# A change to a kernel

A Trainium2 kernel in raw Bass. Each change is traced through the code before it is run; then its result is given, and at the end why.

## The inputs

From the reference program:

~~~python
kernel_name = 'mk_xattn_ffn_d2_seqx_r4_0e161b'
~~~

The reference program's inputs, by name, type and shape:

~~~text
x: float32 [16, 128, 256]
ctx_1024: float32 [16, 128, 256]
mask_Bx1x1xS2_ik0: int32 [16, 1, 1, 128]
L0_xattn_Wq: float32 [256, 256]
L0_xattn_bq: float32 [256]
L0_xattn_Wk: float32 [256, 256]
L0_xattn_bk: float32 [256]
L0_xattn_Wv: float32 [256, 256]
L0_xattn_bv: float32 [256]
L0_xattn_gamma: float32 [256]
L0_xattn_beta: float32 [256]
L0_ffn_Wr: float32 [8, 256]
L0_ffn_br: float32 [8]
L0_ffn_Wl1: float32 [8, 256, 1024]
L0_ffn_bl1: float32 [8, 1024]
L0_ffn_Wl2: float32 [8, 512, 256]
L0_ffn_bl2: float32 [8, 256]
L0_ffn_biases_N: float32 [8]
L1_xattn_Wq: float32 [256, 1024]
L1_xattn_Wk: float32 [256, 1024]
L1_xattn_Wv: float32 [256, 1024]
L1_xattn_Wk_ip: float32 [256, 1024]
L1_xattn_Wv_ip: float32 [256, 1024]
L1_xattn_Wk_ap: float32 [256, 1024]
L1_xattn_Wv_ap: float32 [256, 1024]
L1_xattn_Wo: float32 [1024, 256]
L1_xattn_bo: float32 [256]
L1_xattn_rel_k: float32 [33, 64]
L1_xattn_rel_v: float32 [33, 64]
L1_xattn_alpha: float32 []
L1_xattn_beta: float32 []
L1_ffn_w1: float32 [1024, 256]
L1_ffn_conv_w: float32 [1024, 1, 3]
L1_ffn_conv_b: float32 [1024]
L1_ffn_w2: float32 [256, 1024]
~~~

## The kernel

This version passes the check below. Parts that the changes do not touch are left out, as marked.

~~~python
from contextlib import ExitStack
import itertools
import numpy as np
import concourse.bass as bass
from concourse import mybir
F32 = mybir.dt.float32
BF16 = mybir.dt.bfloat16
I32 = mybir.dt.int32
U32 = mybir.dt.uint32
ALU = mybir.AluOpType
ACT = mybir.ActivationFunctionType
X = mybir.AxisListType.X
P = 128
# ... lines 14 to 88 left out
def layer0(nc, t, shared):
    with ExitStack() as ctx:
        early, used = shared["early"], [0]
        def sb(name, shape, dt=F32):
            n = int(np.prod(shape[1:]))
            if dt != F32 or used[0] + n > early.shape[1]:
                return ctx.enter_context(nc.sbuf_tensor(name, shape, dt))
            a = early[:, used[0]:used[0] + n]
            used[0] += n
            if len(shape) == 3:
                a = a.rearrange("p (a b) -> p a b", a=shape[1])
            if len(shape) == 4:
                a = a.rearrange("p (a b c) -> p a b c", a=shape[1], b=shape[2])
            return a
# ... lines 103 to 111 left out
        ident, before, ones = cst("ident"), cst("before"), cst("ones")
# ... lines 113 to 178 left out
        S = [ps(f"a_S{j}", [P, MT0, P]) for j in range(HPT)]
# ... lines 180 to 297 left out
        def _(pool):
            nc.gpsimd.memset(zeros[:, :], 0.0).then_inc(s_setup, 1)
            nc.gpsimd.memset(shared["mhalf"][:, :], -0.5).then_inc(s_setup, 1)
# ... lines 301 to 305 left out
            def inverse_std(link, eps, ready, done, b, k):
# ... lines 307 to 309 left out
                nc.gpsimd.tensor_tensor(rstd[:, k, 1:2], rstd[:, k, 0:1], shared["mhalf"][:, :], ALU.pow).then_inc(done, 1)
# ... lines 311 to 354 left out
        def _(act):
# ... lines 356 to 378 left out
            def exps(b, p, h):
                act.wait_ge(g["s_max"], 2 * b + h + 1)
                since(act, g["p_mm"], 4 * (b - 1))
                for u in range(HPT // 2):
                    j = h * (HPT // 2) + u
                    for m in range(MT0):
                        ins = nc.scalar.activation(soft[p][h][:, u, m, :], S[j][:, m, :], ACT.Exp, bias=top[:, j, m:m + 1])
# ... lines 386 to 398 left out
            def exp_scores(b):
                act.wait_ge(g["score"], b + 1)
                nc.scalar.activation(escore[:, bass.ds(b, 1), :].rearrange("p o e -> p (o e)"), score[:, :], ACT.Exp,
# ... lines 402 to 735 left out
                    rows = rows_scaled(b - 2)
                if lists:
                    best = choose_best(best)
                if behind:
                    rows_out(b - 2, i - 1, p, rows)
                if lists:
                    best = choose_index(best)
                if behind:
                    rows_stats(b - 2, p)
                if lists:
                    choose(b - 3, choose_hot(b - 3, best))
                if behind:
                    rows_normal(b - 2, i - 1, p)
                if lists:
                    row = list_rows(b - 3, list_counts(b - 3))
                    list_slots(b - 3, i - 2 + p, 1 - p, list_sums(b - 3, row))
            by_batch(steps)(dve)
            dve.wait_ge(g["slot"], NB)
            dve.wait_ge(g["prefix"], NB)
            fin(nc.vector.tensor_tensor(count[:, :], base[:, :], cst("list"), ALU.subtract))
            nc.vector.tensor_copy(count_i[:, :], count[:, :]).then_inc(s_count, 1)
            fin(nc.vector.tensor_tensor(cmp16[:, :, :], count[:, :].unsqueeze(2).to_broadcast([P, NE, NB]),
                                        cst("sizes").unsqueeze(1).to_broadcast([P, NE, NB]), ALU.is_gt))
            fin(nc.vector.tensor_reduce(ntile[:, :], cmp16[:, :, :], X, ALU.add))
            fin(nc.vector.tensor_tensor(cmp8[:, :, :], cst("upto").rearrange("p (a b) -> p a b", a=NE),
                                        ntile[:, :].unsqueeze(1).to_broadcast([P, NE, NE]), ALU.mult))
            fin(nc.vector.tensor_reduce(tile_end[:, :], cmp8[:, :, :], X, ALU.add))
            fin(nc.vector.tensor_tensor(tile_start[:, :], tile_end[:, :], ntile[:, :], ALU.subtract))
            fin(nc.vector.scalar_tensor_tensor(shift[:, :], tile_start[:, :], -float(P), cst("list"), ALU.mult, ALU.add))
            fin(nc.vector.tensor_scalar(last[:, :], tile_end[:, NE - 1:NE], -1.0, None, ALU.add))
            fin(nc.vector.tensor_scalar(tt[:, :], cst("tiles"), last[:, 0:1], None, ALU.min))
            fin(nc.vector.tensor_tensor(cmpt[:, :, :], tile_end[:, :].unsqueeze(1).to_broadcast([P, N_TILES, NE]),
                                        tt[:, :].unsqueeze(2).to_broadcast([P, N_TILES, NE]), ALU.is_le))
            fin(nc.vector.tensor_reduce(te[:, :], cmpt[:, :, :], X, ALU.add))
            nc.vector.tensor_copy(shared["tile_expert"][:, :], te[:, :])
            fin(nc.vector.tensor_tensor(cmpt[:, :, :], cst("expert").unsqueeze(1).to_broadcast([P, N_TILES, NE]),
                                        te[:, :].unsqueeze(2).to_broadcast([P, N_TILES, NE]), ALU.is_equal))
            fin(nc.vector.tensor_tensor(cmpt[:, :, :], cmpt[:, :, :], shift[:, :].unsqueeze(1).to_broadcast([P, N_TILES, NE]), ALU.mult))
            fin(nc.vector.tensor_reduce(tr[:, :], cmpt[:, :, :], X, ALU.add))
            fin(nc.vector.scalar_tensor_tensor(tr[:, :], tt[:, :], float(P), tr[:, :], ALU.mult, ALU.add))
            nc.vector.tensor_copy(shared["tile_row"][:, :], tr[:, :])
            fin.end()
            for n in range(EARLY_HALVES - 4, EARLY_HALVES - 2):
                k, _, rows, bank = text_part(n)
                dve.wait_ge(text_mm, n + 1)
                dve.wait_ge(shared["s_text_out"][k], 16 * (n // TEXT_BANKS))
                nc.vector.tensor_copy(rows, bank).then_inc(text_dv, 1)
def experts(nc, t, shared):
    with ExitStack() as ctx:
        def sb(name, shape, dt=F32):
            return ctx.enter_context(nc.sbuf_tensor(name, shape, dt))
        def ps(name, shape, dt=F32):
            return ctx.enter_context(nc.psum_tensor(name, shape, dt))
        def sem(name):
            shared["semaphores"].append(nc.alloc_semaphore(name=name))
            return shared["semaphores"][-1]
        a, z = CONST_AT["ident"]
        ident = shared["const"][:, a:z]
        w1, w2, b1, b2 = (shared[n] for n in ("w1", "w2", "b1", "b2"))
        tile_expert, tile_row = shared["tile_expert"], shared["tile_row"]
        rows = [sb(f"b_rows{p}", [P, D]) for p in range(2)]
        rowsT = [sb(f"b_rowsT{p}", [P, KD, P]) for p in range(2)]
        gate = [sb(f"b_gate{p}", [P, KH, P]) for p in range(2)]
        hidT = [sb(f"b_hidT{p}", [P, KH, P]) for p in range(2)]
        bias = [sb(f"b_bias{p}", [P, 2 * KH]) for p in range(2)]
# ... lines 801 to 806 stand in the diff
        tot = sb("b_tot", [P, NB])[:, :]
        G = [ps(f"b_G{p}", [P, KH, P]) for p in range(2)]
        U = [ps(f"b_U{p}", [P, KH, P]) for p in range(2)]
        RT = ps("b_RT", [P, KD, P])
        Y = ps("b_Y", [P, D])
        s_b2 = sem("b_bias")
        s_zero = sem("b_zero")
        l_combine = sem("bl_combine")
        s_clear = sem("b_clear")
        s_in = [sem(f"b_in{p}") for p in range(2)]
        s_out = [sem(f"b_out_{p}") for p in range(2)]
        names = "rt_mm rt_sb g_mm u_mm bias_sb w_gate w_up silu hid y_mm y_sb"
        g = {n: sem("b_" + n) for n in names.split()}
        LOOP_FIRST, LOOP_TILES = 2, N_TILES - 3 - 4
        assert LOOP_TILES == 2 * LAYER1_PARTS == 2 * NH
        def by_tile(steps):
            def run(eng):
                for n in range(4):
                    steps(n, n // 2, n % 2)
                with eng.Fori(LOOP_FIRST, LOOP_FIRST + LOOP_TILES // 2) as i:
                    for p in range(2):
                        steps(i * 2 + p, i, p)
                for n in range(2 * LOOP_FIRST + LOOP_TILES, N_TILES):
                    steps(n, n // 2, n % 2)
            return run
        def there(n):
            return not isinstance(n, int) or 0 <= n < N_TILES
        block = ctx.enter_context(nc.Block())
        @block.sync
        def _(sp):
            def load(n, p):
                at = tile_row[0:1, n:n + 1] if isinstance(n, int) else tile_row[0:1, bass.ds(n, 1)]
                row = sp.value_load(at, min_val=0, max_val=NE * ROWS_E - P)
                since(sp, g["rt_mm"], n - 1)
                sp.dma_start(rows[p][:, :], t["lists"][bass.ds(row, P)]).then_inc(s_in[p], 16)
            def store(n, p):
                sp.wait_ge(g["y_sb"], n + 1)
                sp.dma_start(t["expert_out"][bass.ds(n * P, P)], out[p][:, :]).then_inc(s_out[p], 16)
            def steps(n, i, p):
                load(n, p)
                if there(n - 3):
                    store(n - 3, 1 - p)
                if not isinstance(n, int):
                    if p == 0:
                        shared["load_layer1"](sp, i - LOOP_FIRST)
                    else:
                        clear(sp, i - LOOP_FIRST)
            def clear(eng, h):
                eng.wait_ge(s_zero, 1)
                for d in t["prob_rows"]:
                    eng.dma_start(d[:, bass.ds(h, 1), :].rearrange("p o n -> p (o n)"), zeros[:, :]).then_inc(s_clear, 16)
            by_tile(steps)(sp)
            for n in range(N_TILES - 3, N_TILES):
                store(n, n % 2)
            sp.wait_ge(s_out[0], 16 * ((N_TILES + 1) // 2))
            sp.wait_ge(s_out[1], 16 * (N_TILES // 2))
            sp.wait_ge(s_clear, 16 * NH * len(t["prob_rows"]))
        @block.gpsimd
        def _(pool):
            for out in shared["s_text_out"]:
                pool.wait_ge(out, 16 * EARLY_HALVES // TEXT_BANKS)
            nc.gpsimd.memset(zeros[:, :], 0.0).then_inc(s_zero, 1)
        @block.scalar
        def _(act):
            def rows_sb(n, i, p):
                act.wait_ge(g["rt_mm"], n + 1)
                since(act, g["u_mm"], n - 1)
                nc.scalar.activation(rowsT[p][:, :, :], RT[:, :, :], ACT.Copy).then_inc(g["rt_sb"], 1)
            def activate(n, p):
                since(act, g["hid"], n - 1)
                act.wait_ge(g["bias_sb"], n + 1)
                apart(act, g["g_mm"], n + 1)
# ... lines 879 to 884 stand in the diff
            rows_sb(1, 0, 1)
            def steps(n, i, p):
                if there(n + 2):
                    rows_sb(n + 2, i + 1, p)
                if there(n + 1):
                    activate(n + 1, 1 - p)
                if isinstance(n, int) and n == 3:
                    at = 0
                    for s, m in SHORT:
                        act.dma_start(shared["short"][:, at:at + KD * NB * m], t[f"short_ctxT{s}"]).then_inc(shared["s_short"], 16)
                        at += KD * NB * m
            by_tile(steps)(act)
        def expert_of(eng, n):
            at = tile_expert[0:1, n:n + 1] if isinstance(n, int) else tile_expert[0:1, bass.ds(n, 1)]
            return eng.value_load(at, min_val=0, max_val=NE - 1)
        @block.tensor
        def _(pe):
            pe.wait_ge(shared["s_experts"], shared["experts_ready"])
            def transposes(n, i, p):
                pe.wait_ge(s_in[p], 16 * (i + 1))
                since(pe, g["rt_sb"], n)
                for c in range(KD):
                    ins = nc.tensor.transpose(RT[:, c, :], rows[p][:, c * P:(c + 1) * P], ident)
                ins.then_inc(g["rt_mm"], 1)
            def first_products(n, p, dst, h, weights, free, done):
                pe.wait_ge(weights, n + 1)
                pe.wait_ge(g["rt_sb"], n + 1)
                since(pe, free, n - 1)
                for m in range(KH):
                    for c in range(KD):
                        ins = nc.tensor.matmul(dst[p][:, m, :], own[p][h][:, c, m * P:(m + 1) * P], rowsT[p][:, c, :],
                                               start=(c == 0), stop=(c == KD - 1))
                ins.then_inc(done, 1)
            def gates(n, p):
                first_products(n, p, G, 0, g["w_gate"], g["silu"], g["g_mm"])
            def ups(n, p):
                first_products(n, p, U, 1, g["w_up"], g["hid"], g["u_mm"])
            transposes(0, 0, 0)
            gates(0, 0)
            transposes(1, 0, 1)
            ups(0, 0)
            def steps(n, i, p):
                if there(n + 1):
                    gates(n + 1, 1 - p)
                if there(n + 2):
                    transposes(n + 2, i + 1, p)
                if there(n + 1):
                    ups(n + 1, 1 - p)
                e = expert_of(pe, n)
                pe.wait_ge(g["hid"], n + 1)
                since(pe, g["y_sb"], n)
                for k in range(KH):
                    w = w2[:, bass.ds(e, 1), k, :].rearrange("p o n -> p (o n)")
                    ins = nc.tensor.matmul(Y[:, :], hidT[p][:, k, :], w, start=(k == 0), stop=(k == KH - 1))
                ins.then_inc(g["y_mm"], 1)
            by_tile(steps)(pe)
        @block.vector
        def _(dve):
            dve.wait_ge(shared["s_experts"], shared["experts_ready"])
            def combine():
                lk = Link(dve, l_combine, 8)
                lk.begin(0)
                onehot, weights = shared["onehot"], shared["weights"]
                flat = onehot[:, :, :, :].rearrange("p b k e -> p (b k) e")
                lk.add(nc.vector.tensor_tensor(chances.rearrange("p (b k) e -> p b k e", b=NB), onehot[:, :, :, :],
# ... lines 950 to 1067 left out
class Front:
    def __init__(self, nc, t, shared, sb):
# ... lines 1070 to 1072 left out
        self.nc, self.t, self.mhalf = nc, t, shared["mhalf"]
# ... lines 1074 to 1090 left out
    def inverse_std(self, pool, b):
        nc, rstd, agg, lk = self.nc, self.rstd, self.agg, Link(pool, self.l_pool, 2)
        since(pool, self.g["xn"], b)
        apart(pool, self.g["var"], b + 1)
        lk.begin(b)
        lk(nc.gpsimd.tensor_scalar(rstd[:, 0:1], agg[:, 1:2], EPS, None, ALU.add))
        lk(nc.gpsimd.tensor_tensor(rstd[:, 1:2], rstd[:, 0:1], self.mhalf[:, :], ALU.pow))
        nc.gpsimd.tensor_scalar(rstd[:, 2:3], agg[:, 0:1], rstd[:, 1:2], -1.0, ALU.mult, ALU.mult).then_inc(self.g["rstd"], 1)
    def whole_rows(self, pool, b, p):
        apart(pool, self.g["rnd"], b + 1)
        self.nc.gpsimd.tensor_scalar(self.xi[p][:, :], self.rnd[:, :], -ROUND, LEVELS, ALU.add, ALU.min).then_inc(self.g["xi"], 1)
    def normal(self, act, b, p):
        act.wait_ge(self.g["rstd"], b + 1)
        since(act, self.g["rnd"], b)
        self.nc.scalar.activation(self.xn[:, :], self.x_in[p][:, :], ACT.Identity, bias=self.rstd[:, 2:3], scale=self.rstd[:, 1:2])\
            .then_inc(self.g["xn"], 1)
    def rounded(self, act, b):
        act.wait_ge(self.g["inv1"], b + 1)
        since(act, self.g["xi"], b)
        self.nc.scalar.activation(self.rnd[:, :], self.xn[:, :], ACT.Identity, bias=self.round_up[:, 0:1], scale=self.inv1[:, 0:1])\
            .then_inc(self.g["rnd"], 1)
    def statistics(self, dve, b, i, p):
        lk = Link(dve, self.l_norm, 1)
        lk.begin(b)
        since(dve, self.g["var"], b)
        dve.wait_ge(self.s_in[p], 16 * (i + 1))
        done = lk.add(self.nc.vector.bn_stats(self.stat[:, :], self.x_in[p][:, :]))
        since(dve, self.g["rstd"], b)
        lk.wait(done)
        self.nc.vector.bn_aggr(self.agg[:, :], self.stat[:, :]).then_inc(self.g["var"], 1)
    def units(self, dve, b, p):
        nc, lk = self.nc, Link(dve, self.l_in, 2)
        lk.begin(b)
        dve.wait_ge(self.g["xn"], b + 1)
        lk(nc.vector.tensor_reduce(self.peak1[:, :], self.xn[:, :], X, ALU.max, apply_absolute_value=True))
        since(dve, self.g["row1_mm"], b - 1)
        lk(nc.vector.tensor_scalar(self.unit1[p][:, :], self.peak1[:, :], FLOOR, 1.0 / LEVELS, ALU.max, ALU.mult))
        since(dve, self.g["rnd"], b)
        nc.vector.reciprocal(self.inv1[:, :], self.unit1[p][:, :]).then_inc(self.g["inv1"], 1)
def attention1(nc, t, shared):
    with ExitStack() as ctx:
        def sb(name, shape, dt=F32):
            return ctx.enter_context(nc.sbuf_tensor(name, shape, dt))
        def ps(name, shape, dt=F32):
            return ctx.enter_context(nc.psum_tensor(name, shape, dt))
        def sem(name):
            shared["semaphores"].append(nc.alloc_semaphore(name=name))
            return shared["semaphores"][-1]
        const = shared["const"]
        def cst(name):
            a, z = CONST_AT[name]
            return const[:, a:z]
        ident = cst("ident")
        feed = shared["front"]
        weights = dict(shared["layer1"])
        weights["Wv2"] = sb("c_wv2", [P, KD, INNER])[:, :, :]
        weights["Wo"] = shared["b2"]
        assert NE == MT1
        wq, wo = weights["Wq"], weights["Wo"]
        wk, wv = ([weights[f"W{n}{s}"] for s in range(NS)] for n in "kv")
        relT = {n: sb(f"c_rel{n}T", [P, NREL]) for n in "kv"}
        relk = sb("c_steps_k", [P, 2 * NSTEP])
        steps_v = sb("c_steps_v", [P, DH1])
        first_row = sb("c_first_row", [P, DH1])
        first_v = sb("c_first_v", [P, P])
        bo = sb("c_bo", [P, D])
        alphas = sb("c_alphas", [P, 2])
        taps = sb("c_taps", [P, MH, 3])
        tanhs = sb("c_tanhs", [P, 2])
# ... lines 1160 to 1165 stand in the diff
        pick = [sb(f"c_pick{p}", [P, TOPK], I32) for p in two]
        picked = [[sb(f"c_y{p}{k}", [P, D]) for k in range(TOPK)] for p in two]
        x2 = [sb(f"c_x2{p}", [P, D]) for p in two]
        x2b = [sb(f"c_x2b{p}", [P, D]) for p in two]
        x3 = [sb(f"c_x3{p}", [P, D]) for p in two]
        stat = [sb(f"c_stat{p}", [P, 6]) for p in two]
        agg = [sb(f"c_agg{p}", [P, 2]) for p in two]
        rstd = [sb(f"c_rstd{p}", [P, 2]) for p in two]
        xn = [sb(f"c_xn{p}", [P, D]) for p in two]
        xT = sb("c_xT", [P, KD, P])
        qT = [sb(f"c_qT{p}", [P, MT1, P]) for p in two]
        cT = sb("c_cT", [P, KD, 2, TEXT])
        kT = sb("c_kT", [P, MT1, 2, P])
        v = [sb(f"c_v{p}", [P, INNER]) for p in two]
        relw = [sb(f"c_relw{h}", [P, HS, RELW]) for h in two]
        bias = [sb(f"c_bias{p}", [P, NH, TEXT]) for p in two]
        soft = [sb(f"c_soft{p}", [P, NH, P]) for p in two]
        spare = shared["short"]
        short_c, at = {}, 0
        for s, n in SHORT:
            short_c[s] = spare[:, at:at + KD * NB * n].rearrange("p (c n) -> p c n", c=KD)
            at += KD * NB * n
        text_c = [a[:, :, :].rearrange("p h n -> p (h n)") for a in bias]
        value_c = {0: text_c, **{s: [short_c[s][:, c, :] for c in range(KD)] for s, _ in SHORT}}
        short_k = [[v[h][:, k * BG * NSHORT:(k + 1) * BG * NSHORT] for k in two] for h in range(NGROUP)]
        top = sb("c_top", [P, NS, NH])
        total = sb("c_total", [P, NS, NH])
        share = sb("c_share", [P, NS, NH])
        pT = [sb(f"c_pT{k}", [P, 4, P]) for k in range(4)]
        short_v = [[pT[2 * k + w][:, :, :].rearrange("p h n -> p (h n)") for w in two] for k in two]
        far = sb("c_far", [P, NH, TEXT])
        band = [sb(f"c_band{p}", [P, NH, NSTEP]) for p in two]
        bandT = sb("c_bandT", [P, BT, P])
        attT = sb("c_attT", [P, MT1, P])
        S = ps("c_S", [P, NH, P])
        T = [ps(f"c_T{k}", [P, 512]) for k in two]
        O = [ps(f"c_O{h}", [P, MS, P]) for h in two]
        rel_d = [nc.dram_tensor(f"rel_windows{p}", (P, NH, RELW), F32, kind="Internal").ap() for p in two]
        prob_d = t["prob_rows"]
        short_kd = nc.dram_tensor("short_keys", (P, MT1, NB * NSHORT), F32, kind="Internal").ap()
        value_d = t["values"]
        s_w = sem("c_weights")
        s_short = shared["s_short"]
        s_text = sem("c_text_context")
        s_kout = [[sem(f"c_short_keys_out{h}{k}") for k in two] for h in range(NGROUP)]
        s_vout = [sem(f"c_short_values_out{k}") for k in two]
        s_kin = sem("c_short_keys_in")
        s_vin = [sem(f"c_values_in{p}") for p in two]
        s_ctx = sem("c_context")
        s_late = sem("c_late_weights")
        s_setup = sem("c_setup")
        s_alpha = sem("c_alpha")
        s_clear = sem("c_clear")
        s_steps = sem("c_rel_steps")
        s_fold = sem("c_fold")
        s_folded = sem("c_folded")
        s_ffn = sem("c_ffn_weights")
        s_sums = sem("c_ffn_sums")
        s_total = sem("c_ffn_total")
        l_ffn = sem("cl_ffn")
        s_in = [sem(f"c_in{p}") for p in two]
        s_pick = [sem(f"c_picked{p}") for p in two]
        s_relout = [sem(f"c_relout{h}") for h in two]
        s_relin = [sem(f"c_relin{p}") for p in two]
        s_pout = [sem(f"c_pout{p}") for p in two]
        s_pin = [sem(f"c_pin{p}") for p in two]
# ... lines 1232 to 1348 left out
        def _(pool):
# ... lines 1350 to 1360 left out
            def inverse_std(b, p):
# ... lines 1362 to 1364 left out
                nc.gpsimd.tensor_tensor(rstd[p][:, 1:2], rstd[p][:, 0:1], shared["mhalf"][:, :], ALU.pow).then_inc(g["rstd"], 1)
# ... lines 1366 to 1412 left out
        def _(act):
# ... lines 1414 to 1417 left out
                nc.scalar.activation(dst, view(T[k]), ACT.Copy, **kw).then_inc(g["emptied"], 1)
            def parts(m):
                return lambda bank: bank[:, :].rearrange("p (m n) -> p m n", m=m)
            def projected(dst, tiles):
                for a, z in tiles:
                    n = 2 * (z - a)
                    empty(dst[:, a:z, :, 0:TEXT].rearrange("p m q n -> p (m q) n"),
                          lambda bank: bank[:, 0:n * TEXT].rearrange("p (m n) -> p m n", m=n))
            def queries(p, halves):
                for u in halves:
                    empty(qT[p][:, u * MS:(u + 1) * MS, :], parts(MS), scale=SCALE1)
            def short_keys():
                def step(u, first):
                    for k in two:
                        m = u * 2 + k
                        for h in range(NGROUP):
                            turns.n = m * NGROUP + h
                            if not first:
                                act.wait_ge(s_kout[h][k], 16 * u)
                            empty(short_k[h][k], lambda bank: bank[:, 0:BG * NSHORT])
                        for h in range(NGROUP):
                            apart(act, g["emptied"], m * NGROUP + h + 1)
                            act.dma_start(short_kd[:, bass.ds(m, 1), h * BG * NSHORT:(h + 1) * BG * NSHORT].rearrange("p o n -> p (o n)"),
                                          short_k[h][k]).then_inc(s_kout[h][k], 16)
                step(0, True)
                with act.Fori(1, MT1 // 2) as u:
                    step(u, False)
                turns.n = NGROUP * MT1
            def values(tiles):
                for k in tiles:
                    s, a, z = VALUE_TILES[k]
                    since(act, s_vout[k % 2], 32 * ((k - EARLY_TILES) // 2))
                    for w in two:
                        empty(short_v[k % 2][w][0:z - a, :], lambda bank: bank[0:z - a, :])
                        act.wait_ge(g["emptied"], turns.n)
                        act.dma_start(value_d[s][a:z, w * 512:(w + 1) * 512], short_v[k % 2][w][0:z - a, :]).then_inc(s_vout[k % 2], 16)
            def rows():
                empty(xT[:, :, :], lambda bank: bank[:, 0:D].rearrange("p (c n) -> p c n", c=KD))
            def windows(b, i, p, halves, at):
                lo, hi = REL_LO + 1, REL_LO + NREL
                for h in halves:
                    n, k = turns.next()
                    act.wait_ge(g["filled"], n + 1)
                    since(act, s_relout[h], 16 * b)
                    r, w = T[k][:, 0:HS * NSTEP].rearrange("p (h r) -> p h r", h=HS), relw[h]
                    nc.scalar.activation(w[:, :, lo:hi], r, ACT.Copy)
                    nc.scalar.activation(w[:, :, hi:RELW], r[:, :, NSTEP - 1:NSTEP].to_broadcast([P, HS, RELW - hi]), ACT.Copy)\
                        .then_inc(g["emptied"], 1)
                    act.wait_ge(g["emptied"], n + 1)
                    since(act, s_relin[p], 16 * i)
                    act.dma_start(rel_d[p][:, h * HS:(h + 1) * HS, at:RELW], w[:, :, at:RELW]).then_inc(s_relout[h], 16)
            def exps(b, p, h):
                act.wait_ge(g["s_sub"], 2 * b + h + 1)
                hs = slice(h * HS, (h + 1) * HS)
                nc.scalar.activation(soft[p][:, hs, :], soft[p][:, hs, :], ACT.Exp).then_inc(g["s_exp"], 1)
            def bands():
                empty(bandT[:, :, :], parts(BT))
            def attended(b):
                since(act, g["y_mm"], b)
                for h in two:
                    act.wait_ge(g["o_mm"], 2 * b + h + 1)
                    nc.scalar.activation(attT[:, h * MS:(h + 1) * MS, :], O[h][:, :, :], ACT.Copy).then_inc(g["o_sb"], 1)
            def probs(k):
                empty(pT[k][:, :, :], parts(4))
            short_keys()
            values(range(EARLY_TILES, TEXT_TILES))
# ... lines 1484 to 1489 stand in the diff
                queries(q, two)
                windows(q, 0, q, two, 0)
            projected(kT, PAIR_TILES)
            values(range(FIRST_TILES, FIRST_TILES + 2))
            exps(0, 0, 0)
            values(range(FIRST_TILES + 2, FIRST_TILES + 4))
            exps(0, 0, 1)
            values(range(FIRST_TILES + 4, len(VALUE_TILES)))
            assert turns.n == TURNS_AHEAD
            for out in s_kout[0] + s_kout[1]:
                act.wait_ge(out, 16 * (MT1 // 2))
            def behind():
                for k in range(4):
                    probs(k)
            def steps(b, i, p, first, last):
                turns.begin(b, i, p)
                if isinstance(b, int) and b == 1:
                    for k in two:
                        act.wait_ge(s_vout[k], 32 * len(VALUE_TILES[EARLY_TILES:][k::2]))
                if not first:
                    behind()
                if there(b + 2):
                    rows()
                if not first:
                    exps(b, p, 0)
                if p == 1 and there(b + 2):
                    projected(kT, PAIR_TILES[:2])
                    exps(b, p, 1)
                    projected(kT, PAIR_TILES[2:])
                    queries(p, two)
                elif there(b + 2):
                    queries(p, (0,))
                    if not first:
                        exps(b, p, 1)
                    queries(p, (1,))
                else:
                    exps(b, p, 1)
                if not first:
                    bands()
                if there(b + 2):
                    windows(b + 2, i + 1, p, (0,), REL_LO + 1)
                if not first:
                    attended(b - 1)
                if there(b + 2):
                    windows(b + 2, i + 1, p, (1,), REL_LO + 1)
            by_batch(steps)(act)
            behind()
            feed.normal(act, 0, 0)
            bands()
# ... lines 1539 to 1544 stand in the diff
            turns = Turns()
            def turn():
                n, k = turns.next()
                since(pe, g["emptied"], n - 1)
                return n, T[k]
            def taken(n):
                pe.wait_ge(g["emptied"], n + 1)
            def transposes(parts):
                n, bank = turn()
                for j, part in enumerate(parts):
                    ins = nc.tensor.transpose(bank[0:part.shape[1], j * P:(j + 1) * P], part, ident)
                ins.then_inc(g["filled"], 1)
                return n
            def short_keys():
                for m in range(MT1):
                    for h in range(NGROUP):
                        _, bank = turn()
                        dst = bank[:, 0:BG * NSHORT].rearrange("p (b n) -> p b n", b=BG)
                        for s, n in SHORT:
                            a, z = (e - TEXT for e in STREAMS[s])
                            for c in range(KD):
                                ins = nc.tensor.matmul(dst[:, :, a:z], wk[s][:, c, m * P:(m + 1) * P],
                                                       short_c[s][:, c, h * BG * n:(h + 1) * BG * n].rearrange("p (b n) -> p b n", b=BG),
                                                       start=(c == 0), stop=(c == KD - 1))
                        ins.then_inc(g["filled"], 1)
            def values(tiles):
                for s, a, z in tiles:
                    for w in two:
                        n, bank = turn()
                        for c in range(KD):
                            ins = nc.tensor.matmul(bank[0:z - a, :], value_c[s][c][:, a:z], wv[s][:, c, w * 512:(w + 1) * 512],
                                                   start=(c == 0), stop=(c == KD - 1))
                        ins.then_inc(g["filled"], 1)
            def rows(b, p):
                pe.wait_ge(g["xn"], b + 1)
                return transposes([xn[p][:, c * P:(c + 1) * P] for c in range(KD)])
            def projected(weight):
                for first_tile, end in PAIR_TILES:
                    n, bank = turn()
                    dst = bank[:, 0:(end - first_tile) * 2 * TEXT].rearrange("p (m q n) -> p m q n", q=2, n=TEXT)
                    for m in range(first_tile, end):
                        for c in range(KD):
                            ins = nc.tensor.matmul(dst[:, m - first_tile, :, :], weight[:, c, m * P:(m + 1) * P], cT[:, c, :, :],
                                                   start=(c == 0), stop=(c == KD - 1))
                    ins.then_inc(g["filled"], 1)
            def queries(n_rows):
                taken(n_rows)
                for u in two:
                    n, bank = turn()
                    for j in range(MS):
                        m = u * MS + j
                        for c in range(KD):
                            ins = nc.tensor.matmul(bank[:, j * P:(j + 1) * P], wq[:, c, m * P:(m + 1) * P], xT[:, c, :],
                                                   start=(c == 0), stop=(c == KD - 1))
                    ins.then_inc(g["filled"], 1)
            def context(i):
                pe.wait_ge(s_ctx, 32 * (i + 1))
            def distances(p):
                for u in two:
                    n, bank = turn()
                    for j in range(MS):
                        ins = nc.tensor.matmul(bank[:, j * 2 * NSTEP:(j + 1) * 2 * NSTEP], qT[p][:, u * MS + j, :], relk[:, :],
                                               start=True, stop=True)
                    ins.then_inc(g["filled"], 1)
            def scores(b, i, p, h):
# ... lines 1610 to 1834 left out
def feed_forward(nc, t, shared, out):
    with ExitStack() as ctx:
        def sb(name, shape, dt=F32):
            return ctx.enter_context(nc.sbuf_tensor(name, shape, dt))
# ... lines 1839 to 1943 left out
        def _(act):
# ... lines 1945 to 1952 left out
            def activate(b, p, half):
# ... lines 1954 to 1957 left out
                for m, _, region in tiles_of(half):
                    ins = nc.scalar.activation(act_h[p][:, m // 2, :, m % 2], region, ACT.Silu, bias=cbias[:, m:m + 1])
# ... lines 1960 to 2052 left out
                if there(b):
                    scales(b)
                if there(b - 1):
                    output(b - 1)
            by_batch(steps)(pe)
        @block.vector
        def _(dve):
            out_l = Link(dve, l_out, 1)
            def hidden(b, p):
                dve.wait_ge(g["h_mm"], b + 1)
                dve.wait_ge(g["row1_sb"], b + 1)
                since(dve, g["cv_mm"], 2 * (b - 1))
                nc.vector.tensor_tensor(hp[p][:, :, 1:P + 1], H[:, :, :], row1[:, :].unsqueeze(1).to_broadcast([P, MH, P]), ALU.mult)\
                    .then_inc(g["h"], 1)
            def highest(b, p):
                dve.wait_ge(g["silu"], 2 * b + 2)
                since(dve, g["tt_mm"], b)
                nc.vector.tensor_reduce(top[:, :], act_h[p][:, :, :, :].rearrange("p a n u -> p n a u"), mybir.AxisListType.XY, ALU.max, apply_absolute_value=True)\
                    .then_inc(g["top"], 1)
            def scales(b, p):
                out_l.begin(b)
                dve.wait_ge(g["tt_mm"], b + 1)
                out_l(nc.vector.tensor_reduce(peak2[:, :], TT, X, ALU.max))
                since(dve, g["step"], b)
                nc.vector.tensor_scalar(unit2[:, :], peak2[:, :], FLOOR, 1.0 / LEVELS, ALU.max, ALU.mult).then_inc(g["unit2"], 1)
                dve.wait_ge(g["unit2"], b + 1)
                since(dve, g["row2_mm"], b)
                nc.vector.reciprocal(inv2[:, :], unit2[:, :]).then_inc(g["inv2"], 1)
            def scaled(b, p):
                dve.wait_ge(g["row2_sb"], b + 1)
                nc.vector.tensor_tensor(act_h[p][:, :, :, :], act_h[p][:, :, :, :],
                                        row2[:, :].unsqueeze(1).unsqueeze(3).to_broadcast([P, MH // 2, P, 2]), ALU.mult)\
                    .then_inc(g["scaled"], 1)
            def whole_columns(b, p):
                dve.wait_ge(g["rounded"], b + 1)
                since(dve, g["y_mm"], b)
                nc.vector.tensor_scalar(gi[:, :, :], whole[:, :, :], -ROUND, LEVELS, ALU.add, ALU.min).then_inc(g["gi"], 1)
            dve.wait_ge(s_pad, 4)
            def steps(b, i, p):
                if there(b - 1):
                    scaled(b - 1, 1 - p)
                if there(b):
                    highest(b, p)
                if there(b + 2):
                    hidden(b + 2, p)
                if there(b):
                    scales(b, p)
                if there(b - 1):
                    whole_columns(b - 1, 1 - p)
                if there(b + 5):
                    front.statistics(dve, b + 5, i + 2 + p, 1 - p)
                if there(b + 4):
                    front.units(dve, b + 4, p)
            by_batch(steps)(dve)
def layer1(nc, t, shared, out):
    attention1(nc, t, shared)
    feed_forward(nc, t, shared, out)
def release_semaphores(nc, shared):
    nc.clear_and_free_semaphores(shared["semaphores"])
    nc.all_engine_barrier()
    shared["semaphores"] = []
def build(nc, t, out, phases="ABC"):
    with ExitStack() as ctx:
        def sb(name, shape, dt=F32):
            return ctx.enter_context(nc.sbuf_tensor(name, shape, dt))
        shared = {
            "const": sb("const", [P, CONST_W]),
            "mhalf": sb("mhalf", [P, 1]),
            "onehot": sb("onehot", [P, NB, TOPK, NE]),
            "escore": sb("escore", [P, NB, NE]),
            "shift": sb("shift", [P, NE]),
            "slots": sb("slots", [P, NB, TOPK]),
            "weights": sb("weights", [P, NB, TOPK]),
            "tile_rows": sb("tile_rows", [P, NB, TOPK], I32),
            "tile_expert": sb("tile_expert", [P, N_TILES], I32),
            "tile_row": sb("tile_row", [P, N_TILES], I32),
            "semaphores": [],
            "s_experts": ctx.enter_context(nc.semaphore("s_experts")),
            "s_layer1": ctx.enter_context(nc.semaphore("s_layer1")),
            "s_short": ctx.enter_context(nc.semaphore("s_short")),
            "short": sb("short_context", [P, KD * NB * NSHORT]),
            "s_text_out": [ctx.enter_context(nc.semaphore(f"s_text_out{k}")) for k in range(TEXT_BANKS)],
            "early": sb("early", [P, len(L1_EARLY) * KD * INNER + NE * D]),
        }
        size = KD * INNER
        shared["layer1"] = weights = {}
        for n, name in enumerate(L1_EARLY):
            weights[name] = shared["early"][:, n * size:(n + 1) * size].rearrange("p (k n) -> p k n", n=INNER)
        def load_layer1(eng, part):
            n = len(L1_EARLY) * size // LAYER1_PARTS
            eng.dma_start(shared["early"][:, bass.ds(part * n, n)], t["L1_early"][:, bass.ds(part * n, n)]).then_inc(shared["s_layer1"], 16)
        shared["load_layer1"] = load_layer1
        shared["b2"] = shared["early"][:, len(L1_EARLY) * size:].rearrange("p (e d) -> p e d", e=NE)
        t["lists"] = nc.dram_tensor("expert_lists", (NE * ROWS_E, D), F32, kind="Internal").ap()
        t["expert_out"] = nc.dram_tensor("expert_out", (N_TILES * P, D), F32, kind="Internal").ap()
        t["x1"] = nc.dram_tensor("rows_after_attention", (NB, P, D), F32, kind="Internal").ap()
        t["x3"] = nc.dram_tensor("rows_after_attention_1", (NB, P, D), F32, kind="Internal").ap()
        t["values"] = [nc.dram_tensor(f"values{s}", (NB * n, INNER), F32, kind="Internal").ap() for s, n in enumerate(ROWS_OF)]
        t["prob_rows"] = [nc.dram_tensor(f"prob_rows{p}", (P, NH, BANDW), F32, kind="Internal").ap() for p in range(2)]
        with ExitStack() as moe:
            for name, shape in (("w1", [P, NE, KD, 2 * HE]), ("w2", [P, NE, KH, D]), ("b1", [P, NE, 2 * KH])):
                shared[name] = moe.enter_context(nc.sbuf_tensor("moe_" + name, shape, F32))
            def load_experts(eng, e, half):
                s = shared["s_experts"]
                def one(a):
                    return a[bass.ds(e, 1)]
                rows = slice(half * P, (half + 1) * P)
                eng.dma_start(shared["w1"][:, bass.ds(e, 1), half, :], one(t["L0_Wl1"])[:, rows].rearrange("e p n -> p e n")).then_inc(s, 16)
                ks = slice(half * KH // 2, (half + 1) * KH // 2)
                eng.dma_start(shared["w2"][:, bass.ds(e, 1), ks, :].rearrange("p o k n -> p (o k) n"),
                              one(t["L0_Wl2"])[:, half * HE // 2:(half + 1) * HE // 2].rearrange("e (k p) n -> p (e k) n", p=P)).then_inc(s, 16)
            shared["experts_ready"] = 16 * 4 * NE
            shared["load_experts"] = load_experts
            layer0(nc, t, shared)
            release_semaphores(nc, shared)
            experts(nc, t, shared)
        shared["ffn"] = [sb(f"ffn_w{k}", [P, W_N // P], BF16)[:, :] for k in range(2)]
        shared["tap"] = sb("ffn_tap", [P, MH, 3, HALF])
        shared["ffn_unit"] = sb("ffn_unit", [P, 2])
        shared["front"] = Front(nc, t, shared, sb)
        layer1(nc, t, shared, out)
def transposed_context(a):
    a = a.reshape(-1, KD, P).transpose(2, 1, 0)
    return a.reshape(P, -1)
def crossed_halves(a):
    a = a.reshape(2, MH // 2, 2, HALF, -1)
    return np.stack([a[0], a[1][:, ::-1]]).reshape(HID, -1)
def layout1(L1_xattn_Wq, L1_xattn_Wk, L1_xattn_Wv, L1_xattn_Wk_ip, L1_xattn_Wv_ip, L1_xattn_Wk_ap, L1_xattn_Wv_ap, L1_xattn_Wo,
            L1_xattn_bo, L1_xattn_rel_k, L1_xattn_rel_v, L1_xattn_alpha, L1_xattn_beta, L1_ffn_w1, L1_ffn_conv_w, L1_ffn_conv_b,
            L1_ffn_w2):
    early = {"Wq": L1_xattn_Wq, "Wk0": L1_xattn_Wk, "Wk1": L1_xattn_Wk_ip, "Wk2": L1_xattn_Wk_ap, "Wv0": L1_xattn_Wv, "Wv1": L1_xattn_Wv_ip}
    return {
        "L1_early": np.stack([early[n].reshape(KD, P, INNER) for n in L1_EARLY]).transpose(2, 0, 1, 3).reshape(P, -1),
        "L1_Wv0": L1_xattn_Wv, "L1_Wv2": L1_xattn_Wv_ap, "L1_Wo": L1_xattn_Wo, "L1_bo": L1_xattn_bo,
        "L1_relk": np.concatenate([L1_xattn_rel_k.T] * 2), "L1_relv": np.concatenate([L1_xattn_rel_v.T] * 2),
        "L1_relv_rows": np.concatenate([L1_xattn_rel_v[1:]] * BH), "L1_relv_first": L1_xattn_rel_v[0],
        "L1_alphas": np.stack([L1_xattn_alpha, L1_xattn_beta]),
# ... lines 2190 to 2221 left out
~~~

## The check

Each version is built for the chip and then run in the instruction-level simulator with its race detector on. The run must end, and the outputs must be finite and agree with the reference within bounds. A version can fail by a data race, a semaphore race, a deadlock, NaN or inf, wrong values, a read of memory that it has not written, or a refusal by the build. The simulator fills memory that was never written with NaN and refuses most reads of bytes that still belong to an earlier tile.

## Change 1, to the kernel above

~~~diff
--- before.py
+++ after.py
@@ -801,6 +801,7 @@
         own = [[sb(f"b_w{p}{h}", [P, KD, HE]) for h in range(2)] for p in range(2)]
         out = [sb(f"b_out{p}", [P, D]) for p in range(2)]
         zeros = sb("b_zeros", [P, BANDW])
+        warm = sb("b_warm", [P, 1])
         n = NB * TOPK
         chances, shifts = (sb(f"b_{a}", [P, n, NE])[:, :, :] for a in ("chances", "shifts"))
         val, moved = (sb(f"b_{a}", [P, NB, TOPK])[:, :, :] for a in ("val", "moved"))
@@ -879,6 +880,7 @@
                 for m in range(KH):
                     ins = nc.scalar.activation(gate[p][:, m, :], G[p][:, m, :], ACT.Silu, bias=bias[p][:, m:m + 1])
                 ins.then_inc(g["silu"], 1)
+            nc.scalar.activation(warm[:, :], shared["mhalf"][:, :], ACT.Silu)
             rows_sb(0, 0, 0)
             act.dma_start(b2, t["L0_bl2"].partition_broadcast(P)).then_inc(s_b2, 16)
             activate(0, 0)
@@ -1160,6 +1162,7 @@
         coef = sb("c_coef", [P, NS, NH])
         wsum = sb("c_wsum", [P, 2])
         wscale = sb("c_wscale", [P, 2])
+        warm = sb("c_warm", [P, 1])
         two = range(2)
         wf, wunit = [weights[f"Wk{s}"].rearrange("p k n -> p (k n)") for s, _ in SHORT], shared["ffn_unit"]
         x_in = [sb(f"c_x{p}", [P, D]) for p in two]
@@ -1484,6 +1487,7 @@
             act.wait_ge(s_clear, 3)
             act.wait_ge(s_w, W_READY)
             nc.scalar.activation(tanhs[:, :], alphas[:, :], ACT.Tanh).then_inc(s_setup, 1)
+            nc.scalar.activation(warm[:, :], shared["mhalf"][:, :], ACT.Exp)
             for q in two:
                 rows()
                 values((TEXT_TILES + q,))
@@ -1539,6 +1543,7 @@
             act.wait_ge(feed.s_round, 1)
             feed.rounded(act, 0)
             attended(NB - 1)
+            nc.scalar.activation(warm[:, :], shared["mhalf"][:, :], ACT.Silu)
         @block.tensor
         def _(pe):
             pe.wait_ge(shared["s_layer1"], 16 * LAYER1_PARTS)
~~~

### Trace

1. The diff, in order:
 - `warm = sb("b_warm", [P, 1])` adds an fp32 column in `experts`, after `zeros` and before `chances`. It is 4 bytes per partition before any padding.
 - An ACT `Silu` from `shared["mhalf"]` into `warm` comes before `rows_sb(0, 0, 0)`.
 - `warm = sb("c_warm", [P, 1])` is added in `attention1`, after `wscale`.
 - An ACT `Exp` from `mhalf` into it follows the `Tanh`.
 - An ACT `Silu` into the same column follows `attended(NB - 1)`.
 No PSUM bank, semaphore or loop index changes.

2. Who writes `mhalf` before the first new read? In `layer0` the pool does `nc.gpsimd.memset(shared["mhalf"][:, :], -0.5).then_inc(s_setup, 1)`. `build` allocates `"mhalf": sb("mhalf", [P, 1])` in its outer stack, so the bytes stay live through all phases. All P rows and the single column are written. The printed lines show no later writer; the pool's `ALU.pow` lines only read it.

3. Is that memset ordered before the ACT read in `experts`? ACT waits on nothing immediately ahead of the new instruction. Between the phases `build` calls `release_semaphores`, which clears the semaphores and then runs `nc.all_engine_barrier()`. ACT reaches `experts` only after that barrier. The memset was also consumed much earlier by the pool's `pow` in `inverse_std`. The barrier closes this read.

4. Are the operands legal? Each instruction has an SBUF fp32 [128,1] source and an SBUF fp32 [128,1] destination on ScalarE, which reads and writes SBUF. Silu(-0.5) is about -0.19 and exp(-0.5) about 0.61, both finite. `Exp` without an explicit bias already appears in `exps` of `attention1`. No line reads `warm`, so its value reaches no output.

5. Can `b_warm` land on bytes still in use? Some stores outlive `layer0`: the pool in `experts` begins with `pool.wait_ge(out, 16 * EARLY_HALVES // TEXT_BANKS)` over `s_text_out`, and only then clears `zeros`. Those DMAs read the rows returned by `text_part`. If those rows share addresses with the region just after `zeros`, the unwaited ACT write would race with them. The allocation of those rows is in lines left out, so the printed code does not establish an overlap. `rows[p]` is also loaded by SP without a text wait, so experts' memory as a whole is not held by that semaphore. The question remains a risk, not a finding.

6. Does the 4-byte insertion move something harmful? `chances`, `shifts`, `val`, `moved` and `tot` move up slightly, with fp32 alignment kept. Their sizes and views are unchanged. The space total cannot be formed from the printed constants, and growth is tiny.

7. In the first ACT steps of `experts`, `warm` is written, then `rows_sb(0,0,0)` waits for `rt_mm >= 1` and writes `rowsT[0]`. These tensors are separate. Every old wait and increment count stays the same: `rt_sb` becomes 1, then 2 before the loop. A middle trip and the last trip never touch `warm`. No deadlock arises.

8. In `attention1` the first write follows `act.wait_ge(s_clear, 3)` and `act.wait_ge(s_w, W_READY)`. The preceding `Tanh` owns `s_setup`, whose increment is still attached to it. The added `Exp` takes no turn from `turns`, so `turns.n == TURNS_AHEAD` is unaffected.

9. Are the two writes to `c_warm` an unordered overwrite? Both are on ACT, and the Trainium skill's PSUM page calls that queue strict FIFO. Issue order alone is not used here: ACT later executes `act.wait_ge(g["emptied"], n + 1)` inside `windows`, for increments attached to its own activations issued after the `Exp`. With FIFO completion, reaching those values puts the first write before the last.

10. The final `Silu` has no increment, and `feed_forward` may reuse the address of `c_warm`. The two functions have separate stacks and, in `experts`, the printed form is `ctx.enter_context(nc.Block())`. Closing `attention1`'s stack ends its block before the next function allocates. Its tail lines and the exit's instructions are not printed. The preceding `attended(NB - 1)` signals only its own activations, so this last write relies on the phase boundary. Nothing printed lets another engine skip that boundary.

11. Weighing: `mhalf` is initialised and ordered, scratch results are unread, and counts are intact. The riskiest new access is the early `b_warm` write beside outstanding text stores, followed by the unsignalled final `Silu`. For the former, `release_semaphores` closes engine accesses but not necessarily DMAs; no shown overlap makes it fail. A pass is expected, with a data race the main alternative.

Verdict before the run: it passes the check (chance of passing: 72 in 100).

### Result

The version failed with a data race.

~~~text
RaceCondition: Single-core race (core 0)
WRITE(b_warm) without proper synchronization with prior op READ(a_text_v3) that updates s_text_out3 to 32, but this WRITE only waited on s_text_out3 >= 16. The prior op is SDMA packets on HWDGE queue of Activation (qActDynamicHW) engines 0,1,2,3,4,5,6,7,8,9,10,11,12,13,14,15 (#15 on engine 0).
Prior Instruction I-1523 : ACT DMACopy wait:S[a_text_sb]>=6 out=[dt.float32@values0_set+393728:[[1024, 128], [1, 512]]] in=[dt.float32@a_text_v3_set:[[512, 128], [1, 512]]] queue=qActDynamicHW mode=Copy oob_is_err=True cce_op=AluOpType.bypass single_packet=False ant_dge_precooked=True  update:S[s_text_out3]+=16
Current Instruction I-3967 : ACT Activation out=[dt.float32@b_warm_set:[[1, 128], [1, 1]]] in=[dt.float32@mhalf_set:[[1, 128], [1, 1]], 0, 1, 0] func=ActivationFunctionType.Silu 
~~~

## Trying a fix

Step 5 named this fault as a risk: the message shows `b_warm` written over `a_text_v3` with nothing ordering the write after a store that reads it. ACT's observed wait reaches 16 of `s_text_out3`; that store raises it to 32. ACT needs the pool's waits, which keep the allocation unchanged.

~~~diff
--- before.py
+++ after.py
@@ -881,4 +881,6 @@
                     ins = nc.scalar.activation(gate[p][:, m, :], G[p][:, m, :], ACT.Silu, bias=bias[p][:, m:m + 1])
                 ins.then_inc(g["silu"], 1)
+            for stored in shared["s_text_out"]:
+                act.wait_ge(stored, 16 * EARLY_HALVES // TEXT_BANKS)
             nc.scalar.activation(warm[:, :], shared["mhalf"][:, :], ACT.Silu)
             rows_sb(0, 0, 0)
~~~

The waits count every early text store before ACT writes `b_warm`. The pool already waits for the same totals, and `release_semaphores` does not list these semaphores, so no deadlock is expected. No count or space total changes. A hidden fault could remain at `c_warm`, mainly the unsignalled last `Silu` before `feed_forward` reuses its bytes, but the phase boundary likely orders it. A pass is likelier than not. Chance of passing: 80 in 100.

The patched version passed the check.

The run confirms that waiting for the text stores before the `Silu` removes the race; the patched version was not run on a chip. The patch cures the fault with more order than the message requires: it waits on every `s_text_out`, though only `s_text_out3` was reported. ACT's `rows_sb(0, 0, 0)` and its load of `b2` now follow those waits, so their possible overlap with the stores is given up. The stores and the values of `EARLY_HALVES` and `TEXT_BANKS` are in lines left out, so that the awaited total counts every early store rests on the pool's use of the same total; the run shows that it covers the reported store.

## Why change 1 failed

The rule that decides is on the Trainium skill's DMA page: only the full completion count shows that a DMA is done. The barrier between phases does not supply it. Before the change the pool's loop protected `zeros`, and ACT had no such write. On a chip the write could change a source word before it is read and put a wrong number in `values0`; how often was not measured.

The trace in hindsight. Step 5 found the right place but left it as "a risk, not a finding", because "the printed code does not establish an overlap". Step 11 repeated this as "no shown overlap makes it fail", although it admitted that the barrier does not necessarily cover DMAs. The printed code gave strong evidence. `zeros` is protected by a wait on every `s_text_out`, a wait that makes sense if the memory there is still being read by text stores, and `b_warm` was allocated directly after `zeros`. The end of `layer0` still copies text halves with `then_inc(text_dv, 1)`, so text stores near the end of `layer0` were to be expected, though the reported store waits on `a_text_sb` and is not one of these copies' stores. The absence of a text wait on `rows[p]` says nothing about a column placed behind `zeros`.

Step 3 is sound only for the `mhalf` read; it does not order the destination. Step 7's count is loose: `rt_sb` is 2 before `by_tile` starts, but `by_tile` runs four unrolled steps first, so it is 6 before the `Fori`; this has no bearing on the fault. Step 10's suspicion, the unsignalled last `Silu`, was not reported: the patched version keeps that instruction, its destination `c_warm` and its lack of an increment, and it passes.

To carry over. When a new scratch tensor is allocated in a later phase's stack, ask which DMAs of the earlier phase may still read or write the reused bytes, and require the writing engine to be ordered after their full completion count. A wait that guards a neighbouring buffer on another engine is evidence of such a DMA, and gives the new writer no order unless that writer is itself ordered after the wait.
